# A change to a kernel

A Trainium2 kernel in raw Bass. Each change is traced through the code before it is run; then its result is given, and at the end why.

## The inputs

The reference program's inputs, by name, type and shape:

~~~text
x: float32 [16, 100, 128]
ctx_1024: float32 [16, 1444, 128]
mask_BxSxS2_ik0: int32 [16, 100, 1444]
mask_Bx1x1xS2_ik0: int32 [16, 1, 1, 1444]
L0_xattn_W: float32 [128, 128]
L0_xattn_b: float32 [128]
L0_ffn_routers: float32 [4, 128, 16]
L0_ffn_W1: float32 [16, 128, 512]
L0_ffn_W2: float32 [16, 512, 128]
L1_xattn_wq: float32 [128, 128]
L1_xattn_bq: float32 [128]
L1_xattn_wk: float32 [128, 128]
L1_xattn_bk: float32 [128]
L1_xattn_wv: float32 [128, 128]
L1_xattn_bv: float32 [128]
L1_xattn_wo: float32 [128, 128]
L1_xattn_bo: float32 [128]
L1_ffn_W_r: float32 [128, 128]
L1_ffn_W_k: float32 [128, 128]
L1_ffn_W_v: float32 [128, 128]
L1_ffn_mu_r: float32 [128]
L1_ffn_mu_k: float32 [128]
L2_xattn_wq: float32 [128, 128]
L2_xattn_bq: float32 [128]
L2_xattn_wk: float32 [128, 128]
L2_xattn_bk: float32 [128]
L2_xattn_wv: float32 [128, 128]
L2_xattn_bv: float32 [128]
L2_xattn_wo: float32 [128, 128]
L2_xattn_bo: float32 [128]
L2_ffn_router_w: float32 [128, 64]
L2_ffn_router_b: float32 [64]
L2_ffn_w1: float32 [64, 128, 32]
L2_ffn_b1: float32 [64, 32]
L2_ffn_w2: float32 [64, 32, 128]
L2_ffn_b2: float32 [64, 128]
L2_ffn_sw1: float32 [2, 128, 256]
L2_ffn_sb1: float32 [2, 256]
L2_ffn_sw2: float32 [2, 256, 128]
L2_ffn_sb2: float32 [2, 128]
L3_xattn_Wq: float32 [128, 128]
L3_xattn_bq: float32 [128]
L3_xattn_Wkv: float32 [128, 256]
L3_xattn_bkv: float32 [256]
L3_xattn_Wproj: float32 [128, 128]
L3_xattn_bproj: float32 [128]
L3_xattn_gq: float32 [8]
L3_xattn_gk: float32 [8]
L3_ffn_Wg: float32 [128, 8]
L3_ffn_W1: float32 [8, 128, 512]
L3_ffn_b1: float32 [8, 512]
L3_ffn_W2: float32 [8, 512, 128]
L3_ffn_b2: float32 [8, 128]
~~~

## The kernel

This version passes the check below. Parts that the changes do not touch are left out, as marked.

~~~python
from contextlib import ExitStack
import concourse.bass as bass
from concourse import mybir
F32 = mybir.dt.float32
F32R = mybir.dt.float32r
I32 = mybir.dt.int32
U32 = mybir.dt.uint32
ALU = mybir.AluOpType
ACT = mybir.ActivationFunctionType
X = mybir.AxisListType.X
B, SQ, D = 16, 100, 128
SK = 1444
NT = B * SQ
KT = (SK + 127) // 128
KLAST = SK - 128 * (KT - 1)
H, HD = 16, 8
GH = 4
GROUPS = H // GH
GQ = GH * SQ
TG = 4
BG = B // TG
NTG = NT // TG
# ... lines 23 to 40 left out
    def __init__(self, eng, sem, per=0):
        self.eng, self.sem, self.per, self.base, self.n = eng, sem, per, 0, 0
# ... lines 43 to 45 left out
    def done(self, ins):
        ins.then_inc(self.sem, 1)
        self.n += 1
        self.eng.wait_ge(self.sem, self.base + self.n)
class Scope:
# ... lines 51 to 61 left out
    def sb(self, name, shape, dtype=F32):
        return self.stack.enter_context(self.nc.sbuf_tensor(f"{self.tag}_{name}", shape, dtype))
# ... lines 64 to 68 left out
    def sems(self, names):
        return [self.sem(n) for n in names.split()]
# ... lines 71 to 75 left out
        block = c.block()
        @block.sync
        def _(sp):
            sp.dma_start(k.x[:, :, :], ins["x"].rearrange("b q d -> q b d")).then_inc(x_in, 16)
            sp.wait_ge(x_in, 16)
# ... lines 81 to 112 left out
        def _(dve):
            dve.wait_ge(made, 1)
            ch = Chain(dve, made)
            ch.n = 1
            ch.done(dve.tensor_reduce(k.groupmask[:, :], k.headmask[:, :].rearrange("p (g j) -> p j g", j=GH), X, ALU.add))
            ch.done(dve.tensor_reduce(k.first[:, :], k.inhead[:, :, :], X, ALU.add))
            ch.done(dve.tensor_scalar(k.negident[:, :], k.ident[0:H, 0:H], -1.0, None, ALU.mult))
# ... lines 120 to 128 left out
        block = c.block()
        if loads is not None:
            @block.sync
            def _(sp):
                loads(sp)
        @block.vector
        def _(dve):
            ch = Chain(dve, step)
            for h, s in enumerate(halves):
                ch.done(dve.tensor_reduce(total[:, s], k.x[:, s, :], X, ALU.add))
                ch.done(dve.tensor_scalar(mean[:, s], total[:, s], 1.0 / D, None, ALU.mult))
                dve.tensor_tensor(centred[:, s, :], k.x[:, s, :],
                                  mean[:, s].unsqueeze(2).to_broadcast([SQ, B // 2, D]), ALU.subtract).then_inc(centred_ready, 1)
            for h, s in enumerate(halves):
                dve.wait_ge(squared, h + 1)
                ch.done(dve.tensor_reduce(spread[:, s], square[:, s, :], X, ALU.add))
                dve.tensor_scalar(var[:, s], spread[:, s], 1.0 / D, 1e-5, ALU.mult, ALU.add).then_inc(var_ready, 1)
            for h, s in enumerate(halves):
                dve.wait_ge(std_ready, h + 1)
                ch.done(dve.reciprocal(inv[:, s], std[:, s]))
                for g in range(h * TG // 2, (h + 1) * TG // 2):
                    s = slice(g * BG, (g + 1) * BG)
                    dve.tensor_tensor(square[:, s, :], centred[:, s, :],
                                      inv[:, s].unsqueeze(2).to_broadcast([SQ, BG, D]), ALU.mult).then_inc(xn_ready, 1)
        @block.tensor
        def _(pe):
            for g in range(TG):
                pe.wait_ge(xn_ready, g + 1)
                for j in range(BG):
                    last = pe.transpose(turned[:, g, j * SQ:(j + 1) * SQ], square[:, g * BG + j, :], k.ident[0:SQ, 0:SQ])
                last.then_inc(turned_ready, 1)
        @block.scalar
        def _(act):
            act.preload_act_table(ACT.Sqrt)
            for h, s in enumerate(halves):
                act.wait_ge(centred_ready, h + 1)
                act.activation(square[:, s, :], centred[:, s, :], ACT.Square).then_inc(squared, 1)
            for h, s in enumerate(halves):
                act.wait_ge(var_ready, h + 1)
                act.activation(std[:, s], var[:, s], ACT.Sqrt).then_inc(std_ready, 1)
            for g in range(TG):
                act.wait_ge(turned_ready, g + 1)
                act.copy(k.xnT[:, g * NTG:(g + 1) * NTG], turned[:, g, 0:NTG]).then_inc(copied, 1)
def l0_attention(nc, k, m, ins):
    with Scope(nc, "l0a") as c:
        w = c.sb("w", [128, D])
        bias = c.sb("b", [128, 1])
# ... lines 176 to 180 left out
        qT = c.sb("qT", [128, B, SQ])
# ... lines 182 to 187 left out
        probs = c.sb("probs", [SQ, 2, SK])
# ... lines 189 to 193 left out
        py = c.ps("py", [128, 2, 512])
# ... lines 195 to 199 left out
        q1_ready, scored, masked, maxed, exped, turned, kept, outed, added, step = c.sems(
            "q1_ready scored masked maxed exped turned kept outed added step")
        block = c.block()
# ... lines 203 to 284 left out
        def _(act):
# ... lines 286 to 292 left out
            def turns(b, j):
                act.wait_ge(turned, b + 3)
                act.wait_ge(outed, b + 1)
                act.copy(probsT[:, j, 0:KT - 1, :],
                         ps[:, j, 0:128 * (KT - 1)].rearrange("p (t q) -> p t q", q=128)[:, :, 0:SQ]).then_inc(step, 1)
                act.copy(probsT[0:KLAST, j, KT - 1, :],
                         ps[0:KLAST, j, 128 * (KT - 1):128 * (KT - 1) + SQ]).then_inc(step, 1)
                act.wait_ge(step, 2 * b + 2)
                act.sem_inc(kept, 1)
            act.sem_inc(turned, 2)
            act.sem_inc(outed, 2)
# ... lines 304 to 313 left out
        def _(dve):
            dve.sem_inc(added, 2)
# ... lines 316 to 322 left out
            def maxes(b, h, j):
                dve.tensor_copy(q1[:, j, :], qT[:, b, :]).then_inc(q1_ready, 1)
                dve.wait_ge(mask_in[j], 16 * h + 16)
                dve.tensor_scalar(dropped[:, j, :], mask[:, j, :], -1.0, 1.0, ALU.mult, ALU.add).then_inc(masked, 1)
                dve.wait_ge(masked, b + 1)
                dve.wait_ge(scored, b + 1)
# ... lines 329 to 331 left out
                dve.tensor_reduce(negmax[:, j:j + 1], logits[:, j, :], X, ALU.max, negate=True).then_inc(maxed, 1)
            def adds(b, j):
                dve.wait_ge(exped, b + 1)
# ... lines 335 to 350 left out
PC = 2 * (HD + 1)
VC = GROUPS * PAIRS * PC
UNITS = KT * GROUPS
SPAN = 3
SLOTS = UNITS // SPAN
# ... lines 356 to 362 stand in the diff
        self.anyvalid = o.sb("anyvalid", [128, B])
def keys_values(nc, k, store, ins):
    with Scope(nc, "kv") as c:
        w = c.sb("w", [128, 3, 2, D])
        cols = c.sb("cols", [128, 4])
        eps = c.sb("eps", [128, 1])
        maskcol = c.sb("maskcol", [128, B, KT], I32)
# ... lines 370 to 376 stand in the diff
        klog = c.sb("klog", [128, 512])
        kinv = c.sb("kinv", [128, 3, 512])
        kp = c.ps("kp", [128, 3, 512])
        vp = c.ps("vp", [128, 3, 512])
        np_ = c.ps("np", [128, 2, 512])
        w_in, mask_in = c.sems("w_in mask_in")
# ... lines 383 to 390 stand in the diff
        @block.sync
        def _(sp):
            for n in (1, 2, 3):
                sp.dma_start(w[:, n - 1, 0, :], ins[f"wk{n}"]).then_inc(w_in, 16)
                sp.dma_start(w[:, n - 1, 1, :], ins[f"wv{n}"]).then_inc(w_in, 16)
                sp.dma_start(cols[:, n - 1:n], ins[f"bk{n}"]).then_inc(w_in, 16)
            sp.dma_start(cols[:, 3:4], ins["gk3"]).then_inc(w_in, 16)
            sp.dma_start(maskcol[:, :, :], ins["keymask_cols"]).then_inc(mask_in, 16)
# ... lines 399 to 407 stand in the diff
                    sp.wait_ge(v_full, 3 * i + 3)
                    sp.dma_start(ctxT[:, b % 2, 0:SK], ins["ctxT"][b + 2]).then_inc(ctx_in[b % 2], 16)
            for j in range(2):
                sp.wait_ge(k_out[j], 16 * len(ITEMS) // 2)
            for j in range(3):
                sp.wait_ge(v_out[j], 16 * B)
        @block.tensor
        def _(pe):
            pe.wait_ge(w_in, 160)
# ... lines 417 to 426 stand in the diff
                pe.wait_ge(sq_made, 3 * b + ci + 1)
                if 3 * b + ci >= 2:
                    pe.wait_ge(n_logged, 3 * b + ci - 1)
# ... lines 430 to 436 stand in the diff
                last.then_inc(v_full, 1)
            for i, (b, n) in enumerate(ITEMS):
# ... lines 439 to 449 left out
        def _(act):
            act.preload_act_table_set("natural_log_exp_and_others")
            act.wait_ge(w_in, 160)
            def high(i, n, ci):
                a, m = KCHUNKS[ci]
# ... lines 455 to 467 stand in the diff
            def inverse(b, ci):
                a, m = KCHUNKS[ci]
                q = 3 * b + ci
                act.wait_ge(n_full, q + 1)
                if q:
                    act.wait_ge(inv_made, q)
                act.activation(klog[:, 0:m], np_[:, q % 2, 0:m], ACT.Ln, bias=eps[:, 0:1]).then_inc(n_logged, 1)
                act.wait_ge(n_logged, q + 1)
                if b:
                    act.wait_ge(normal, q - 2)
                act.activation(kinv[:, ci, 0:m], klog[:, 0:m], ACT.Exp, scale=-0.5).then_inc(inv_made, 1)
            for i, (b, n) in enumerate(ITEMS):
                for ci in range(3):
                    if n < 3:
                        high(i, n, ci)
                    else:
                        raw(i, b, ci)
                for ci in range(3):
                    if n == 1:
                        act.wait_ge(v_full, 3 * i + ci + 1)
                        if ci == 0:
                            act.wait_ge(tails, 5)
# ... lines 490 to 496 stand in the diff
        def _(dve):
            ch = Chain(dve, step)
            dve.memset(ctxT[:, 0, SK:], 0.0).then_inc(tails, 1)
            dve.memset(ctxT[:, 1, SK:], 0.0).then_inc(tails, 1)
# ... lines 501 to 504 left out
            dve.sem_inc(ones_made, 2)
            dve.wait_ge(mask_in, 16)
            ch.done(dve.tensor_scalar(store.keep[:, :, :], maskcol[:, :, :], 0, None, ALU.not_equal))
            dve.tensor_reduce(anyrow[:, :], store.keep[:, :, :], X, ALU.max).then_inc(counted, 1)
            dve.wait_ge(counted, 2)
            ch.done(dve.tensor_scalar(store.anyvalid[:, :], np_[:, 0, 0:B], 1.0, None, ALU.min))
            ch.done(dve.tensor_scalar(none[:, :], store.anyvalid[:, :], -1.0, 1.0, ALU.mult, ALU.add))
            dve.tensor_tensor(store.keep[:, :, :], store.keep[:, :, :], none[:, :].unsqueeze(2).to_broadcast([128, B, KT]),
# ... lines 513 to 515 left out
            def heads(j, ci):
                return vst[:, j, 4 * ci:4 * ci + 4, :].rearrange("p t (h e) -> p (t h) e", e=HD + 1)[:, :, 0:HD]
            for i, (b, n) in enumerate(ITEMS):
# ... lines 519 to 529 stand in the diff
                            dve.wait_ge(v_out[n - 1], 16 * b)
                        from_ = vp[:, ci, :].rearrange("p (h e) -> p h e", e=HD)
                        if n == 2:
# ... lines 533 to 555 stand in the diff
    with Scope(nc, f"a{layer}") as c:
        wq = c.sb("wq", [128, D])
        wo = c.sb("wo", [128, D])
# ... lines 559 to 565 stand in the diff
        masks_in = c.sem("masks_in")
# ... lines 567 to 575 stand in the diff
            names = ["bq", "bv"] + (["gq"] if normed else [])
            for n, name in enumerate(names):
                sp.dma_start(cols[:, n:n + 1], ins[f"{name}{layer}"]).then_inc(cols_in, 16)
            sp.dma_start(wo[:, :], ins[f"wo{layer}"]).then_inc(w_in, 16)
            sp.dma_start(bo[:, :], ins[f"bo{layer}"].partition_broadcast(SQ)).then_inc(cols_in, 16)
            for b in range(2):
                load_keys(sp, b)
# ... lines 583 to 595 stand in the diff
        bound = c.sb("bound", [1, 2])
# ... lines 597 to 605 stand in the diff
            batchrow = c.sb("batchrow", [B, GQ])
# ... lines 607 to 636 stand in the diff
                at = 32 * g + (HD + 1) * j
                sp.dma_start(wo2[at:at + HD, p, :], ins[f"wo{layer}"][h * HD:(h + 1) * HD, :]).then_inc(wo_in, 16)
            for b in range(2, B):
# ... lines 640 to 648 stand in the diff
            for g in range(TG):
                pe.matmul(score[:, g * 512:g * 512 + NTG], wq[:, :], k.xnT[:, g * NTG:(g + 1) * NTG],
                          start=True, stop=True).then_inc(q_full, 1)
            if normed:
                for g in range(TG):
                    pe.wait_ge(q_ready, g + 1)
                    pe.matmul(score[:, g * 512:g * 512 + NTG], k.blockavg[:, :],
                              qsq[:, g * NTG:(g + 1) * NTG], start=True, stop=True).then_inc(q_full, 1)
# ... lines 657 to 662 left out
            def mix(b, t):
# ... lines 664 to 667 left out
                pe.wait_ge(exped, b * SLOTS + (4 * t + 3) // SPAN + 1)
                for p in range(PAIRS):
                    for g in range(GROUPS):
                        u = 4 * t + g
                        last = pe.matmul(numer[32 * g:32 * g + PC, p * 2 * SQ:(p + 1) * 2 * SQ],
# ... lines 673 to 675 left out
                                         start=(t == 0 and p == 0), stop=(t == KT - 1), skip_group_check=True)
                last.then_inc(mixed, 1)
            def maxima(b):
                j = b % 2
                if b:
                    pe.wait_ge(exped, b * SLOTS)
                    pe.wait_ge(added, b - 1)
                if masked:
                    pe.wait_ge(row_ready, b + 1)
                for h in range(H):
                    pe.wait_ge(max_free, b * H + h + 1)
# ... lines 687 to 694 stand in the diff
                    last.then_inc(max_full, 1)
                pe.wait_ge(max_free, b * H + H + 2)
                pe.transpose(misc[0:H, 0:SQ], rowmax[:, :], k.ident[0:SQ, 0:SQ]).then_inc(turned, 1)
                pe.wait_ge(shift_ready, b + 1)
            def scores(b, s, shifted):
                j, n = b % 2, b * SLOTS + s
                if n >= 2:
                    pe.wait_ge(exped, n - 1)
# ... lines 703 to 710 stand in the diff
                            last = pe.matmul(to, droprows[:, t * 128:(t + 1) * 128], batchrow[:, :], start=False, stop=True)
                last.then_inc(scored, 1)
# ... lines 713 to 720 stand in the diff
                        if b < B:
                            scores(b, s, shifted)
                        for t in range(KT):
                            at = (4 * t + 3) // SPAN + 2
                            if at == s and b < B:
                                mix(b, t)
                            if at == s + SLOTS and b:
# ... lines 728 to 738 left out
            pe.wait_ge(wo_in, 16 * H)
            pe.wait_ge(cleared, 2)
            pe.wait_ge(flag_ready, 1)
            pe.sem_inc(parted, 1)
# ... lines 743 to 748 left out
        def _(act):
            act.wait_ge(cols_in, COLS)
            if normed:
                steps = Chain(act, a_step)
                act.preload_act_table_set("natural_log_exp_and_others")
                act.wait_ge(q_free, 1)
# ... lines 755 to 761 stand in the diff
            for n in range(B * SLOTS):
                b, s = divmod(n, SLOTS)
                act.wait_ge(scored, n + 1)
                if n >= NP:
                    pb, ps_ = divmod(n - NP, SLOTS)
                    act.wait_ge(mixed, pb * KT + (ps_ * SPAN + SPAN - 1) // GROUPS + 1)
                act.activation(probs[:, n % NP, :].rearrange("p (g q) -> p g q", g=SPAN), slot_ps[:, n % 2, :, 0:GQ],
                               ACT.Exp, scale=HSCALE).then_inc(exped, 1)
        @block.vector
        def _(dve):
            steps = Chain(dve, d_step)
            dve.memset(wo2[:, :, :], 0.0).then_inc(cleared, 1)
            if normed:
                dve.memset(eps[:, :], 1e-6).then_inc(q_free, 1)
            dve.wait_ge(cols_in, COLS)
            for g in range(TG):
                s = slice(g * BG, (g + 1) * BG)
                dve.wait_ge(q_full, g + 1)
                steps.done(dve.tensor_scalar(qT[:, s, :], score[:, g * 512:g * 512 + NTG].rearrange("p (b q) -> p b q", q=SQ),
                                             cols[:, 0:1], None, ALU.add))
                if masked:
                    steps.done(dve.tensor_tensor(qT[:, s, :], qT[:, s, :],
                                                 store.anyvalid[:, s].unsqueeze(2).to_broadcast([128, BG, SQ]), ALU.mult))
                if normed:
                    dve.tensor_tensor(qsq[:, g * NTG:(g + 1) * NTG].rearrange("p (b q) -> p b q", q=SQ), qT[:, s, :], qT[:, s, :],
                                      ALU.mult).then_inc(q_ready, 1)
            if normed:
                for g in range(TG):
# ... lines 790 to 804 stand in the diff
            if masked:
                dve.wait_ge(masks_in, 16)
                steps.done(dve.memset(droprows[:, :], 0.0))
                steps.done(dve.tensor_scalar(droprows[:, 0:SK], maskrow[:, :], 0, None, ALU.not_equal))
                steps.done(dve.tensor_reduce(any16[:, :], droprows[:, 0:SK], X, ALU.max))
                steps.done(dve.tensor_scalar(any16[:, :], any16[:, :], -NEG, None, ALU.mult))
                steps.done(dve.tensor_scalar(droprows[:, 0:SK], droprows[:, 0:SK], -1.0, any16[:, 0:1], ALU.add, ALU.mult))
            dve.wait_ge(bound_full, 1)
            steps.done(dve.tensor_reduce(bound[:, 0:1], numer[0:1, 0:B * H], X, ALU.max))
            steps.done(dve.tensor_scalar(bound[:, 1:2], bound[:, 0:1], SAFE / HSCALE, -1.0, ALU.is_lt, ALU.mult))
            dve.memset(numer[:, :], 0.0).then_inc(numer_free, 1)
# ... lines 816 to 830 stand in the diff
                if masked:
                    dve.tensor_copy(batchrow[:, :], k.ident[0:B, b:b + 1].to_broadcast([B, GQ])).then_inc(row_ready, 1)
                for h in range(H):
                    dve.wait_ge(max_full, b * H + h + 1)
                    dve.tensor_reduce(rowmax[:, h:h + 1], score[0:SQ, (h % 2) * 1536:(h % 2) * 1536 + SK], X, ALU.max)\
                        .then_inc(max_free, 1)
                dve.wait_ge(turned, b + 1)
                dve.tensor_tensor(shift[:, :, :], misc[0:H, 0:SQ].unsqueeze(1).to_broadcast([H, H, SQ]),
                                  k.negident[:, :].unsqueeze(2).to_broadcast([H, H, SQ]), ALU.mult).then_inc(shift_ready, 1)
            def batches(shifted):
# ... lines 841 to 843 left out
                if shifted:
                    dve.sem_inc(max_free, 2)
                for b in range(B + 1):
# ... lines 847 to 850 left out
                    if b:
                        dve.wait_ge(mixed, b * KT)
# ... lines 853 to 856 left out
                        dve.sem_inc(numer_free, 1)
# ... lines 858 to 865 left out
            dve.sem_inc(parted, 1)
# ... lines 867 to 871 left out
def softmax_rows(dve, act_done, ch, logits, top, e, total, inv, probs, exp_ready, exped, E):
    wide = lambda a: a.unsqueeze(2).to_broadcast([SQ, B, E])
    ch.done(dve.tensor_reduce(top[:, :], logits[:, :, :], X, ALU.max))
    dve.tensor_tensor(e[:, :, :], logits[:, :, :], wide(top[:, :]), ALU.subtract).then_inc(exp_ready, 1)
    dve.wait_ge(exped, act_done)
# ... lines 877 to 888 left out
def l1_ffn(nc, k, ins):
    with Scope(nc, "f1") as c:
# ... lines 891 to 904 left out
        part = c.sb("part", [SQ, B, D])
        ps = c.ps("ps", [128, TG, 512])
        pv = c.ps("pv", [128, TG, 512])
        k_full, relued, squared, r_full, gated, v_full, step = c.sems(
            "k_full relued squared r_full gated v_full step")
        block = c.block()
# ... lines 911 to 952 left out
        def _(act):
            for g in range(TG):
                act.wait_ge(k_full, g + 1)
                act.activation(act_k[:, g * NTG:(g + 1) * NTG], ps[:, g, 0:NTG], ACT.Relu).then_inc(relued, 1)
            for g in range(TG):
                act.wait_ge(r_full, g + 1)
                act.activation(gate[:, g * BG:(g + 1) * BG, :], ps[0:SQ, g, :].rearrange("q (b d) -> q b d", d=D),
                               ACT.Sigmoid).then_inc(gated, 1)
def l2_ffn(nc, k, ins):
    with Scope(nc, "f2") as c:
# ... lines 963 to 979 left out
        logits, e, probs, left, chosen = (c.sb(n, [SQ, B, E2]) for n in "logits e probs left chosen".split())
# ... lines 981 to 988 left out
        py = c.ps("py", [128, 2, 512])
# ... lines 990 to 993 left out
        block = c.block()
        CH = HC2 + SC2
        @block.sync
        def _(sp):
            sp.wait_ge(cut, 3)
            for part in range(2):
                sp.dma_start(picker[part * E2:(part + 1) * E2, :, :].bitcast(F32), picked[:, :, :]).then_inc(picker_in, 16)
        @block.gpsimd
        def _(pool):
            band = picked[:, :, :].rearrange("e c (j f) -> e (c j) f", f=H2)
            pool.memset(picked[:, :, :], 1.0).then_inc(cut, 1)
            for n, sign in enumerate((-1, 1)):
                pool.wait_ge(cut, n + 1)
                pool.affine_select(out=band, in_=band, pattern=[[sign, E2], [0, H2]], base=0, channel_multiplier=-sign,
                                   compare_op=ALU.is_ge, fill=0.0).then_inc(cut, 1)
# ... lines 1009 to 1070 left out
        def _(pe):
# ... lines 1072 to 1093 left out
            def group(g):
# ... lines 1095 to 1107 left out
                for j in range(BG):
                    to = py[0:SQ, 0, j * D:(j + 1) * D]
# ... lines 1110 to 1129 left out
def all_experts(nc, k, experts, E, func, gates, acc):
    with Scope(nc, "f3d") as c:
# ... lines 1132 to 1135 left out
        py = c.ps("py", [128, 2, 512])
        h_full, h_ready, y_full, y_added, own_ready, step = c.sems(
            "h_full h_ready y_full y_added own_ready step")
        block = c.block()
        HALVES = E // 2
        @block.sync
        def _(sp):
            with sp.Fori(1, HALVES) as i:
                for j in range(2):
                    sp.wait_ge(y_full, TG * (2 * i + j) - TG + 2)
                    experts.load(sp, 2 * i + j, j)
# ... lines 1147 to 1183 left out
        def _(act):
            act.sem_inc(h_ready, FC)
            act.preload_act_table(func)
            def ups(e, i, j):
                act.wait_ge(w_in[j], W_IN * i + W_IN)
                for g in range(TG):
                    s = TG * e + g
                    act.wait_ge(y_full, s + 1)
                    for ci in range(FC):
                        act.wait_ge(h_full, FC * s + ci + 1)
                        act.activation(hidden[:, g % 2, ci, :], ph[:, ci, 0:NTG], func,
                                       bias=b1[:, j, ci:ci + 1]).then_inc(h_ready, 1)
            act.sem_inc(y_full, 2)
            with act.Fori(0, HALVES) as i:
                ups(2 * i, i, 0)
                ups(2 * i + 1, i, 1)
        @block.vector
        def _(dve):
            dve.sem_inc(y_added, 2)
            def adds(e, j):
                dve.tensor_copy(own[:, j, :], gates[:, :, e]).then_inc(own_ready, 1)
                dve.wait_ge(own_ready, e + 1)
                for g in range(TG):
                    s = TG * e + g
                    dve.wait_ge(y_full, s + 3)
                    for jb in range(BG):
                        b = g * BG + jb
                        dve.scalar_tensor_tensor(acc[:, b, :], py[0:SQ, g % 2, jb * D:(jb + 1) * D], own[:, j, b:b + 1],
                                                 acc[:, b, :], ALU.mult, ALU.add).then_inc(step, 1)
                    dve.wait_ge(step, s * BG + BG)
                    dve.sem_inc(y_added, 1)
            with dve.Fori(0, HALVES) as i:
                adds(2 * i, 0)
                adds(2 * i + 1, 1)
def l0_round(nc, k, m, ins, layer):
    rows_, router = m.rows, m.router
    with Scope(nc, f"f0r{layer}") as c:
        logits, e, probs, hit, onehot, pos = (c.sb(n, [SQ, B, E0]) for n in "logits e probs hit onehot pos".split())
        before = c.sb("before", [SQ, B + 1, E0])
# ... lines 1223 to 1238 left out
        py = c.ps("py", [128, 2, 512])
# ... lines 1240 to 1246 left out
        block = c.block()
# ... lines 1248 to 1251 left out
        def groups(eng, group):
# ... lines 1253 to 1257 left out
        def _(sp):
            sp.wait_ge(sorted_, 16 * B)
            for i in range(BLOCKS // GB):
                sp.dma_start(xs[:, i * GB:(i + 1) * GB, :],
                             m.sorted[i * GB * 128:(i + 1) * GB * 128, :].rearrange("(s p) d -> p s d", p=128))\
                    .then_inc(xs_in[i], 16)
            for i in range(BLOCKS // GB):
                sp.wait_ge(ys_ready, C + (i + 1) * GB)
                sp.dma_start(m.outputs[i * GB * 128:(i + 1) * GB * 128, :].rearrange("(s p) d -> p s d", p=128),
                             ys[:, i * GB:(i + 1) * GB, :]).then_inc(ys_out, 16)
        @block.gpsimd
        def _(pool):
            pool.wait_ge(slot_ready, 1)
            if layer == 0:
                pool.wait_ge(m.cleared, 16 * -(-BLOCKS * 128 // NT))
            for b in range(B):
                pool.indirect_dma_start(m.sorted, bass.IndirectOffsetOnAxis(slot[:, b:b + 1], 0),
                                        rows_[:, b, :], None).then_inc(sorted_, 16)
            pool.wait_ge(sorted_, 16 * B)
            pool.wait_ge(ys_out, 16 * (BLOCKS // GB))
            for b in range(B):
                pool.indirect_dma_start(rows_[:, b, :], None, m.outputs,
                                        bass.IndirectOffsetOnAxis(slot[:, b:b + 1], 0)).then_inc(fetched[b // BG], 16)
# ... lines 1281 to 1337 left out
        def _(act):
            act.preload_act_table(ACT.Exp)
            act.wait_ge(exp_ready, 1)
            act.activation(e[:, :, :], e[:, :, :], ACT.Exp).then_inc(exped, 1)
            act.preload_act_table(ACT.Silu)
            act.sem_inc(silued, C)
            def group(i, head, tail):
                for n in range(GB):
                    s = i * GB + n
                    act.wait_ge(up_full, s + 2)
                    act.wait_ge(down_full, s + 1)
                    act.activation(hidden[:, n % 2, :, :], ph[:, n % 2, :].rearrange("p (c q) -> p c q", q=128),
                                   ACT.Silu).then_inc(silued, 1)
            groups(act, group)
            for g in range(TG if more else 0):
                act.wait_ge(rows_turned, g + 1)
                act.copy(k.xnT[:, g * NTG:(g + 1) * NTG], ph[:, g % 2, 0:NTG]).then_inc(copied, 1)
        @block.vector
        def _(dve):
# ... lines 1357 to 1394 left out
            def keep(s, j):
# ... lines 1396 to 1426 left out
    for layer in range(L0):
# ... lines 1428 to 1439 left out
        self.weights_in, self.router_in, self.cleared = o.sems("weights_in router_in cleared")
def l3_ffn(nc, k, ins):
    with Scope(nc, "f3") as o:
        gates = o.sb("gates", [SQ, B, E3])
        experts = Experts(o, ins)
        with Scope(nc, "f3r") as c:
# ... lines 1446 to 1454 left out
            logits, e, probs, hit, one1, one2, rest, pos, before, keep, left = (
# ... lines 1456 to 1463 left out
            routed, exp_ready, exped, ones_ready, counted, gated, turned, turned_in, b2_full, step = c.sems(
# ... lines 1465 to 1490 left out
            def _(act):
                act.preload_act_table(ACT.Exp)
                act.wait_ge(exp_ready, 1)
                act.activation(e[:, :, :], e[:, :, :], ACT.Exp).then_inc(exped, 1)
                act.wait_ge(turned, 1)
                act.copy(gatesT[:, :].rearrange("e (g t) -> e g t", g=TG), pt[0:E3, :, 0:NTG]).then_inc(turned_in, 1)
# ... lines 1497 to 1543 left out
        block = c.block()
        @block.sync
        def _(sp):
            sp.dma_start(out.rearrange("b q d -> q b d"), k.x[:, :, :]).then_inc(stored, 16)
            sp.wait_ge(stored, 16)
class Shared:
    pass
def program(nc, ins, out):
    k = Shared()
    with Scope(nc, "k") as c:
# ... lines 1554 to 1558 left out
        k.groupmask = c.sb("groupmask", [128, GH])
# ... lines 1560 to 1572 left out
        store = KeyStore(nc, c)
# ... lines 1574 to 1634 left out
~~~

## The check

Each version is built for the chip and then run in the instruction-level simulator with its race detector on. The run must end, and the outputs must be finite and agree with the reference within bounds. A version can fail by a data race, a semaphore race, a deadlock, NaN or inf, wrong values, a read of memory that it has not written, or a refusal by the build. The simulator fills memory that was never written with NaN and refuses most reads of bytes that still belong to an earlier tile.

## Change 1, to the kernel above

~~~diff
--- before.py
+++ after.py
@@ -356,7 +356,7 @@
 NP = 6
 class KeyStore:
     def __init__(self, nc, o):
-        self.keys = {n: nc.dram_tensor(f"keys{n}", (B, 2, 128, SK), F32, kind="Internal").ap() for n in (1, 2, 3)}
+        self.keys = {n: nc.dram_tensor(f"keys{n}", (B, 128, SK), F32, kind="Internal").ap() for n in (1, 2, 3)}
         self.values = {n: nc.dram_tensor(f"values{n}", (B, 128, KT * VC), F32, kind="Internal").ap() for n in (1, 2, 3)}
         self.peak = o.sb("peak", [128, 3, B])
         self.keep = o.sb("keep", [128, B, KT])
@@ -370,7 +370,7 @@
         anyrow = c.sb("anyrow", [128, B])
         none = c.sb("none", [128, B])
         ctxT = c.sb("ctxT", [128, 2, KT * 128])
-        split = c.sb("split", [128, 2, 2, SK])
+        keys = c.sb("keys", [128, 2, SK])
         vst = c.sb("vst", [128, 3, KT, VC])
         kraw = c.sb("kraw", [128, SK])
         ksq = c.sb("ksq", [128, 3, 512])
@@ -383,8 +383,9 @@
         ctx_in = c.sems("ctx_in0 ctx_in1")
         k_out = c.sems("k_out0 k_out1")
         v_out = c.sems("v_out0 v_out1 v_out2")
-        k_full, k_high, k_split, v_full, v_made, ones_made, sq_made, raw_made, n_full, n_logged, inv_made = c.sems(
-            "k_full k_high k_split v_full v_made ones_made sq_made raw_made n_full n_logged inv_made")
+        v_made = c.sems("v_made0 v_made1 v_made2")
+        k_full, k_made, v_full, ones_made, sq_made, raw_made, n_full, n_logged, inv_made = c.sems(
+            "k_full k_made v_full ones_made sq_made raw_made n_full n_logged inv_made")
         counted, step, tails, normal, logged = c.sems("counted step tails normal logged")
         block = c.block()
         ITEMS = [(b, n) for b in range(B) for n in (1, 2, 3)]
@@ -399,9 +400,12 @@
             for b in range(2):
                 sp.dma_start(ctxT[:, b, 0:SK], ins["ctxT"][b]).then_inc(ctx_in[b], 16)
             for i, (b, n) in enumerate(ITEMS):
-                sp.wait_ge(k_split, 3 * i + 3)
-                sp.dma_start(store.keys[n][b].rearrange("h p s -> p h s"), split[:, i % 2, :, :]).then_inc(k_out[i % 2], 16)
-                sp.wait_ge(v_made, 3 * i + 3)
+                if n < 3:
+                    sp.wait_ge(k_made, 6 * b + 3 * n)
+                else:
+                    sp.wait_ge(normal, 3 * b + 3)
+                sp.dma_start(store.keys[n][b], keys[:, i % 2, :]).then_inc(k_out[i % 2], 16)
+                sp.wait_ge(v_made[n - 1], 3 * b + 3)
                 sp.wait_ge(ones_made, b + 3)
                 sp.dma_start(store.values[n][b], vst[:, n - 1, :, :].rearrange("p t c -> p (t c)")).then_inc(v_out[n - 1], 16)
                 if n == 3 and b + 2 < B:
@@ -417,10 +421,20 @@
             pe.wait_ge(tails, 2)
             pe.wait_ge(counted, 1)
             pe.matmul(np_[:, 0, 0:B], k.ones[:, :], anyrow[:, :], start=True, stop=True).then_inc(counted, 1)
+            def key_read(b, n, ci):
+                if n == 1:
+                    pe.wait_ge(sq_made, 3 * b - 2 + ci)
+                else:
+                    pe.wait_ge(k_made, 6 * b + 3 * (n - 2) + ci + 1)
+            def value_read(b, n, ci):
+                if n == 1:
+                    pe.wait_ge(v_made[2], 3 * b - 2 + ci)
+                else:
+                    pe.wait_ge(v_made[n - 2], 3 * b + ci + 1)
             def key(i, b, n, ci):
                 a, m = KCHUNKS[ci]
                 if i:
-                    pe.wait_ge(k_split, 3 * i - 2 + ci)
+                    key_read(b, n, ci)
                 pe.matmul(kp[:, ci, 0:m], w[:, n - 1, 0, :], ctxT[:, b % 2, a:a + m], start=True, stop=True).then_inc(k_full, 1)
             def norm(b, ci):
                 a, m = KCHUNKS[ci]
@@ -430,7 +444,7 @@
                 pe.matmul(np_[:, (3 * b + ci) % 2, 0:m], k.blockavg[:, :], ksq[:, ci, 0:m], start=True, stop=True).then_inc(n_full, 1)
             def value(i, b, n, ci):
                 if i:
-                    pe.wait_ge(v_made, 3 * i - 2 + ci)
+                    value_read(b, n, ci)
                 for t in range(4 * ci, 4 * ci + 4):
                     last = pe.matmul(vp[:, ci, (t % 4) * D:(t % 4 + 1) * D], ctxT[:, b % 2, t * 128:(t + 1) * 128],
                                      w[:, n - 1, 1, :], start=True, stop=True)
@@ -455,13 +469,13 @@
                 act.wait_ge(k_full, 3 * i + ci + 1)
                 if ci == 0 and i >= 2:
                     act.wait_ge(k_out[i % 2], 16 * (i // 2))
-                act.activation(split[:, i % 2, 0, a:a + m].bitcast(F32R), kp[:, ci, 0:m], ACT.Identity,
-                               bias=cols[:, n - 1:n]).then_inc(k_high, 1)
+                    act.wait_ge(logged, i - 1)
+                act.activation(keys[:, i % 2, a:a + m], kp[:, ci, 0:m], ACT.Identity, bias=cols[:, n - 1:n]).then_inc(k_made, 1)
             def raw(i, b, ci):
                 a, m = KCHUNKS[ci]
                 act.wait_ge(k_full, 3 * i + ci + 1)
                 if b:
-                    act.wait_ge(k_split, 3 * i - 6)
+                    act.wait_ge(normal, 3 * b - 2 + ci)
                     act.wait_ge(n_full, 3 * b - 2 + ci)
                 act.activation(kraw[:, a:a + m], kp[:, ci, 0:m], ACT.Identity, bias=cols[:, 2:3]).then_inc(raw_made, 1)
                 act.activation(ksq[:, ci, 0:m], kp[:, ci, 0:m], ACT.Square, bias=cols[:, 2:3]).then_inc(sq_made, 1)
@@ -490,7 +504,7 @@
                             if b:
                                 act.wait_ge(v_out[0], 16 * b)
                         act.copy(vst[:, 0, 4 * ci:4 * ci + 4, :].rearrange("p t (h e) -> p (t h) e", e=HD + 1)[:, :, 0:HD],
-                                 vp[:, ci, :].rearrange("p (h e) -> p h e", e=HD)).then_inc(v_made, 1)
+                                 vp[:, ci, :].rearrange("p (h e) -> p h e", e=HD)).then_inc(v_made[0], 1)
                     if n == 3:
                         inverse(b, ci)
         @block.vector
@@ -519,11 +533,6 @@
                 j = i % 2
                 for ci in range(3):
                     a, m = KCHUNKS[ci]
-                    high, low = split[:, j, 0, a:a + m], split[:, j, 1, a:a + m]
-                    if n < 3:
-                        dve.wait_ge(k_high, 3 * (i - b) + ci + 1)
-                        dve.scalar_tensor_tensor(low.bitcast(F32R), kp[:, ci, 0:m], cols[:, n - 1:n], high,
-                                                 ALU.add, ALU.subtract).then_inc(k_split, 1)
                     if n > 1:
                         dve.wait_ge(v_full, 3 * i + ci + 1)
                         if ci == 0 and b:
@@ -533,23 +542,25 @@
                             keep = store.keep[:, b, 4 * ci:4 * ci + 4]
                             dve.tensor_tensor(vst[:, 1, 4 * ci:4 * ci + 4, :].rearrange("p t (h e) -> p t h e", e=HD + 1)[:, :, :, 0:HD],
                                               vp[:, ci, :].rearrange("p (t h e) -> p t h e", t=4, e=HD),
-                                              keep.unsqueeze(2).unsqueeze(3).to_broadcast([128, 4, H, HD]), ALU.mult).then_inc(v_made, 1)
+                                              keep.unsqueeze(2).unsqueeze(3).to_broadcast([128, 4, H, HD]), ALU.mult).then_inc(v_made[1], 1)
                         else:
-                            dve.tensor_copy(heads(2, ci), from_).then_inc(v_made, 1)
+                            dve.tensor_copy(heads(2, ci), from_).then_inc(v_made[2], 1)
                     if n == 3:
                         q = 3 * b + ci
                         dve.wait_ge(inv_made, q + 1)
-                        dve.scalar_tensor_tensor(kraw[:, a:a + m], kraw[:, a:a + m], cols[:, 3:4], kinv[:, ci, 0:m],
+                        if ci == 0:
+                            dve.wait_ge(k_out[j], 16 * (i // 2))
+                            dve.wait_ge(logged, i - 1)
+                        dve.scalar_tensor_tensor(keys[:, j, a:a + m], kraw[:, a:a + m], cols[:, 3:4], kinv[:, ci, 0:m],
                                                  ALU.mult, ALU.mult).then_inc(normal, 1)
-                        dve.wait_ge(normal, q + 1)
-                        if ci == 0 and i >= 2:
-                            dve.wait_ge(k_out[j], 16 * (i // 2))
-                        ch.done(dve.tensor_copy(high.bitcast(F32R), kraw[:, a:a + m]))
-                        dve.tensor_tensor(low.bitcast(F32R), kraw[:, a:a + m], high, ALU.subtract).then_inc(k_split, 1)
                 if n == 2:
                     dve.tensor_copy(vst[:, 1, :, :].rearrange("p t (h e) -> p t h e", e=HD + 1)[:, :, :, HD],
                                     store.keep[:, b, :].unsqueeze(2).to_broadcast([128, KT, H])).then_inc(ones_made, 1)
-                dve.tensor_reduce(store.peak[:, n - 1, b:b + 1], split[:, j, 0, :], X, ALU.max,
+                if n < 3:
+                    dve.wait_ge(k_made, 6 * b + 3 * n)
+                else:
+                    dve.wait_ge(normal, 3 * b + 3)
+                dve.tensor_reduce(store.peak[:, n - 1, b:b + 1], keys[:, j, :], X, ALU.max,
                                   apply_absolute_value=True).then_inc(logged, 1)
 def heads_attention(nc, k, ins, layer, store):
     masked, normed = layer == 2, layer == 3
@@ -559,7 +570,7 @@
         wo2 = c.sb("wo2", [128, PAIRS, D])
         cols = c.sb("cols", [128, 4])
         bo = c.sb("bo", [SQ, D])
-        kstack = c.sb("kstack", [128, 2, GROUPS * SK + 128 - KLAST], F32R)
+        kT = c.sb("kT", [128, 2, KT * 128])
         v = c.sb("v", [128, 2, KT, VC])
         w_in, wo_in, cols_in, cleared = c.sems("w_in wo_in cols_in cleared")
         k_in, v_in = c.sems("k_in0 k_in1"), c.sems("v_in0 v_in1")
@@ -567,9 +578,7 @@
         maskrow = c.sb("maskrow", [B, SK], I32) if masked else None
         def load_keys(sp, b):
             j = b % 2
-            for part in range(4):
-                sp.dma_start(kstack[32 * part:32 * part + 32, j, 0:GROUPS * SK].rearrange("p (g s) -> p g s", g=GROUPS).bitcast(F32),
-                             store.keys[layer][b][part % 2].rearrange("(g p) s -> p g s", g=GROUPS)).then_inc(k_in[j], 16)
+            sp.dma_start(kT[:, j, 0:SK], store.keys[layer][b]).then_inc(k_in[j], 16)
             sp.dma_start(v[:, j, :, :].rearrange("p t c -> p (t c)"), store.values[layer][b]).then_inc(v_in[j], 16)
         def loads(sp):
             sp.dma_start(wq[:, :], ins[f"wq{layer}"]).then_inc(w_in, 16)
@@ -583,13 +592,12 @@
             if masked:
                 sp.dma_start(maskrow[:, :], ins["keymask"].rearrange("b o s -> (b o) s")).then_inc(masks_in, 16)
         layernorm(nc, k, f"ln{layer}", loads=loads)
-        qrep = c.sb("qrep", [128, GROUPS, B, SQ])
+        qT = c.sb("qT", [128, B, SQ])
         qmax = c.sb("qmax", [128, B])
         prod = c.sb("prod", [128, B])
         bvrep = c.sb("bvrep", [128, SQ])
-        qstack = c.sb("qstack", [128, 2, H, SQ], F32R)
+        qblock = c.sb("qblock", [128, 2, GH, SQ])
         probs = c.sb("probs", [128, NP, SPAN * GQ])
-        qparts = c.sb("qparts", [128, 2, NT])
         own = c.sb("own", [128, PAIRS, SQ])
         rden = c.sb("rden", [128, PAIRS, SQ])
         att = c.sb("att", [128, PAIRS, SQ])
@@ -597,9 +605,6 @@
         unsafe = c.sb("unsafe", [1, 1], I32)
         rowmax = c.sb("rowmax", [SQ, H])
         shift = k.xnT[0:H, :].rearrange("h (a q) -> h a q", q=SQ)
-        early = probs[:, :, :].rearrange("p n c -> p (n c)")
-        qT = early[:, 0:NT].rearrange("p (b q) -> p b q", q=SQ)
-        qsq = early[:, NT:2 * NT]
         if masked:
             droprows = c.sb("droprows", [B, KT * 128])
             any16 = c.sb("any16", [B, 1])
@@ -607,30 +612,23 @@
         if normed:
             eps = c.sb("eps", [128, 1])
             qlog = c.sb("qlog", [128, 512])
+            qinv = c.sb("qinv", [128, NT])
+            qsq = probs[:, :, :].rearrange("p n c -> p (n c)")[:, 0:NT]
         score = c.ps("score", [128, 2 * SPAN * 512])
         numer = c.ps("numer", [128, 512])
         misc = c.ps("misc", [128, 512])
         slot_ps = score[:, :].rearrange("p (s g c) -> p s g c", s=2, g=SPAN)
-        q_full, q_free, q_ready, q_split = c.sems("q_full q_free q_ready q_split")
-        rep_in = c.sems("rep_in0 rep_in1")
+        q_full, q_free, q_ready = c.sems("q_full q_free q_ready")
         bias_full, prod_ready, bound_full, flag_ready, parted = c.sems("bias_full prod_ready bound_full flag_ready parted")
-        scored, exped, mixed, qstack_ready = c.sems("scored exped mixed qstack_ready")
+        scored, exped, mixed, qblock_ready = c.sems("scored exped mixed qblock_ready")
         numer_free, own_ready, den_full, att_ready, y_full, added = c.sems(
             "numer_free own_ready den_full att_ready y_full added")
         max_full, max_free, turned, shift_ready, row_ready = c.sems("max_full max_free turned shift_ready row_ready")
         d_step, f_step, a_step, m_step = c.sems("d_step f_step a_step m_step")
         block = c.block()
         COLS = 16 * (3 + (1 if normed else 0))
-        def replicate(eng, groups, done):
-            for part, n in enumerate((0, 0, 1, 1)):
-                if part in (0, 2):
-                    eng.wait_ge(q_split, n + 1)
-                for g in groups:
-                    eng.dma_start(qrep[32 * part:32 * part + 32, g, :, :].rearrange("p b q -> p (b q)"),
-                                  qparts[32 * g:32 * g + 32, n, :]).then_inc(done, 16)
         @block.sync
         def _(sp):
-            replicate(sp, range(2, GROUPS), rep_in[1])
             sp.wait_ge(cleared, 1)
             for h in range(H):
                 g, p, j = h // GH, h % GH // 2, h % 2
@@ -640,9 +638,6 @@
                 sp.wait_ge(scored, (b - 1) * SLOTS)
                 sp.wait_ge(mixed, (b - 1) * KT)
                 load_keys(sp, b)
-        @block.gpsimd
-        def _(pool):
-            replicate(pool, range(0, 2), rep_in[0])
         @block.tensor
         def _(pe):
             pe.wait_ge(w_in, 32)
@@ -687,8 +682,8 @@
                     g = h // GH
                     for a, m in KCHUNKS:
                         at = (h % 2) * 1536 + a
-                        last = pe.matmul(score[0:SQ, at:at + m], qstack[:, j, h, :],
-                                         kstack[:, j, g * SK + a:g * SK + a + m], start=True, stop=not masked)
+                        last = pe.matmul(score[0:SQ, at:at + m], qblock[32 * g:32 * g + 32, j, h % GH, :],
+                                         kT[32 * g:32 * g + 32, j, a:a + m], start=True, stop=not masked)
                         if masked:
                             last = pe.matmul(score[0:SQ, at:at + m], batchrow[:, 0:SQ], droprows[:, a:a + m],
                                              start=False, stop=True)
@@ -703,8 +698,8 @@
                 for i in range(SPAN):
                     t, g = divmod(s * SPAN + i, GROUPS)
                     to = slot_ps[:, n % 2, i, 0:GQ]
-                    last = pe.matmul(to, kstack[:, j, g * SK + t * 128:g * SK + (t + 1) * 128],
-                                     qstack[:, j, g * GH:(g + 1) * GH, :], start=True, stop=not shifted)
+                    last = pe.matmul(to, kT[32 * g:32 * g + 32, j, t * 128:(t + 1) * 128],
+                                     qblock[32 * g:32 * g + 32, j, :, :], start=True, stop=not shifted)
                     if shifted:
                         last = pe.matmul(to, k.ones[0:H, :], shift[:, g * GH:(g + 1) * GH, :], start=False, stop=not masked)
                         if masked:
@@ -713,8 +708,8 @@
             def batches(shifted):
                 for b in range(B + 1):
                     if b < B:
-                        pe.wait_ge(k_in[b % 2], 64 * (b // 2) + 64)
-                        pe.wait_ge(qstack_ready, b + 1)
+                        pe.wait_ge(k_in[b % 2], 16 * (b // 2) + 16)
+                        pe.wait_ge(qblock_ready, b + 1)
                         if shifted:
                             maxima(b)
                     for s in range(SLOTS):
@@ -755,7 +750,7 @@
                 for g in range(TG):
                     act.wait_ge(q_full, TG + g + 1)
                     steps.done(act.activation(qlog[:, 0:NTG], score[:, g * 512:g * 512 + NTG], ACT.Ln, bias=eps[:, 0:1]))
-                    act.activation(qparts[:, 0, g * NTG:(g + 1) * NTG], qlog[:, 0:NTG], ACT.Exp, scale=-0.5).then_inc(q_free, 1)
+                    act.activation(qinv[:, g * NTG:(g + 1) * NTG], qlog[:, 0:NTG], ACT.Exp, scale=-0.5).then_inc(q_free, 1)
                     act.wait_ge(q_free, g + 2)
             else:
                 act.preload_act_table(ACT.Exp)
@@ -790,15 +785,12 @@
                     s = slice(g * BG, (g + 1) * BG)
                     dve.wait_ge(q_free, g + 2)
                     steps.done(dve.scalar_tensor_tensor(qT[:, s, :], qT[:, s, :], cols[:, 2:3],
-                                                        qparts[:, 0, g * NTG:(g + 1) * NTG].rearrange("p (b q) -> p b q", q=SQ),
+                                                        qinv[:, g * NTG:(g + 1) * NTG].rearrange("p (b q) -> p b q", q=SQ),
                                                         ALU.mult, ALU.mult))
-            dve.tensor_copy(qparts[:, 0, :].bitcast(F32R), early[:, 0:NT]).then_inc(q_split, 1)
-            dve.wait_ge(q_split, 1)
-            dve.tensor_tensor(qparts[:, 1, :].bitcast(F32R), early[:, 0:NT], qparts[:, 0, :], ALU.subtract).then_inc(q_split, 1)
             dve.tensor_copy(bvrep[:, :], cols[:, 1:2].to_broadcast([128, SQ])).then_inc(prod_ready, 1)
             steps.done(dve.tensor_reduce(qmax[:, :], qT[:, :, :], X, ALU.max, apply_absolute_value=True))
             dve.tensor_tensor(prod[:, :], qmax[:, :], store.peak[:, layer - 1, :], ALU.mult).then_inc(prod_ready, 1)
-            dve.memset(kstack[:, :, GROUPS * SK:].bitcast(F32), 0.0).then_inc(cleared, 1)
+            dve.memset(kT[:, :, SK:], 0.0).then_inc(cleared, 1)
             dve.wait_ge(bias_full, 1)
             steps.done(dve.tensor_tensor(bo[:, :], bo[:, :], misc[0:SQ, 0:D], ALU.add))
             steps.done(dve.tensor_tensor(k.x[:, :, :], k.x[:, :, :], bo[:, :].unsqueeze(1).to_broadcast([SQ, B, D]), ALU.add))
@@ -816,15 +808,11 @@
             dve.tensor_scalar(unsafe[:, :], bound[:, 1:2], 1.0, None, ALU.add).then_inc(flag_ready, 1)
             def block_queries(b):
                 j = b % 2
-                if b == 0:
-                    for n in range(2):
-                        dve.wait_ge(rep_in[n], 128)
                 if b >= 2:
                     dve.wait_ge(scored, (b - 1) * SLOTS)
-                dve.tensor_tensor(qstack[:, j, :, :].rearrange("p (g j) q -> p g j q", j=GH),
-                                  qrep[:, :, b, :].unsqueeze(2).to_broadcast([128, GROUPS, GH, SQ]),
-                                  k.groupmask[:, :].unsqueeze(1).unsqueeze(3).to_broadcast([128, GROUPS, GH, SQ]),
-                                  ALU.mult).then_inc(qstack_ready, 1)
+                dve.tensor_tensor(qblock[:, j, :, :], qT[:, b, :].unsqueeze(1).to_broadcast([128, GH, SQ]),
+                                  k.groupmask[:, :].unsqueeze(2).to_broadcast([128, GH, SQ]),
+                                  ALU.mult).then_inc(qblock_ready, 1)
             def maxima(b):
                 if b:
                     dve.wait_ge(scored, b * SLOTS)
~~~

### Trace

1. Hunks in order.
   - `store.keys` loses its half axis and becomes (B,128,SK).
   - `split` becomes `keys` [128,2,SK].
   - `v_made` becomes three semaphores; `k_high`/`k_split` become `k_made`.
   - The sp stores wait on `k_made` or `normal`, then on `v_made[n-1]`.
   - PE gets `key_read` and `value_read`.
   - ACT `high` writes `keys` and adds a `logged` wait; `raw` waits on `normal`.
   - DVE drops the low halves, writes normalized keys straight into `keys`, and waits before the peak reduce.
   - In attention, `kstack` becomes `kT` [128,2,1536], `qrep`/`qstack`/`qparts` become `qT`/`qblock`/`qinv`, and `qsq` aliases `probs`.
   - `replicate` and the gpsimd block go.
   - Score and maxima matmuls contract 32 partitions at 32*g, and `k_in` counts by 16.

2. `k_made` values. Only ACT increments it, three times for n=1 and three for n=2. After (b,1) it is 6b+3, after (b,2) 6b+6. The wait `6 * b + 3 * n` gives 3 and 6 at b=0, 51 and 54 at b=8, 93 and 96 at b=15. These match.

3. Can PE overwrite `kp[:, ci]` too early?
   - For n=2 the last reader is `high` of (b,1), chunk ci, increment 6b+ci+1; the formula gives that.
   - For n=3 it is 6b+3+ci+1, also given.
   - For n=1 the last readers are the two activations of `raw` at b-1. `sq_made` reaches 3(b-1)+ci+1 = 3b-2+ci on the second. The Trainium skill's TensorE page says ScalarE is strict FIFO, so the first read is behind the same increment.

4. `value_read`. Item (b,1) follows (b-1,3), so `v_made[2]` >= 3b-2+ci; (b,2) needs `v_made[0]` 3b+ci+1; (b,3) needs `v_made[1]` 3b+ci+1. ACT increments [0], DVE [1] and [2], so each semaphore has one incrementing engine. sp's `3 * b + 3` is the full three chunks.

5. Reuse of `keys[:, i%2]`.
   - Item i follows item i-2, whose store is number i//2 of its parity. i=2 waits for 16, i=3 for 16, i=25 for 192, i=47 for 368. Final total is 24 stores, 384, equal to `16 * len(ITEMS) // 2`.
   - The peak reduce of i-2 is increment i-1 of `logged`. ACT waits for it in `high`, DVE before its n=3 write; for i=2 that is 1, the reduce of item 0.
   - Only one store per parity can be in flight, since item i cannot be written before store i-2 has fully arrived. No mixed 16s.

6. `kraw`: DVE reads chunk ci of b-1 at `normal` 3b-2+ci, exactly what `raw` waits for. The write of `kinv` still waits `normal, q - 2`, which is 3b+ci-2. The removed `k_split` wait guarded only reads that no longer exist. DVE reads `kraw` after `inv_made`, issued later on ACT's FIFO than `raw`.

7. Do the new waits form a cycle?
   - ACT at (b,2) needs `logged` 3b, the reduce of (b-1,3). That needs `normal` 3b, hence `inverse(b-1)`, earlier on ACT.
   - DVE at (b,3) needs store (b,1); sp reaches it after finishing (b-1,3) and needs `k_made` 6b+3, all earlier work.
   - PE's item loop is left out. Its `key_read` and `value_read` waits ask for reads of item i-1, and ACT's `logged` wait reaches only item i-2, so these new waits make no back edge.

8. Peak reduce: for n<3 all three chunks are in by `k_made` 6b+3n; for n=3 DVE waits its own `normal` 3b+3. The three chunks cover 0:SK, so no NaN is read.

9. Transfer shapes: `keys[:, i%2, :]` is [128,1444] to DRAM [128,1444], and the load is the same into `kT[:, j, 0:SK]`. One load per batch adds 16, and PE waits 16*(b//2)+16: 16,16,32,32. Reload of b waits `scored` (b-1)*SLOTS, which covers every read of b-2; maxima for b-2 precede those scores in the queue.

10. The pad `kT[:, :, SK:]` is 92 columns. The t=11 tile reads 1408:1536. DVE memsets the pad with the second `cleared` increment, and `pe.wait_ge(cleared, 2)` stands at the end of PE's setup. The first increment, for `wo2`, is on the same engine.

11. Query side.
    - `qT` is written under `steps.done`, so `block_queries(0)` reads completed data.
    - Groupmask[p,j] sums headmask over g, selecting heads with h%4=j. On partitions 32g..32g+31 this leaves the eight rows of head 4g+j, the same heads as `kT[32g:32g+32]`.
    - Broadcast shapes are all [128,4,100]. Contracting 32 rows gives the right dot product, column order (j,q), 400 columns. For maxima, `h % GH` picks j.
    - Rewriting `qblock[:, j]` at b=2 waits `scored` SLOTS, after batch 0.

12. With `replicate` gone, is `score` still free when scores begin? `qblock_ready` follows DVE's reads of the projection. In the normed case DVE also waits `q_free` up to 5, after every Ln and Exp. So banks are released. `qsq` in `probs` columns 0:1600 is read by PE before the first `scored`, and ACT writes probs only after that. `qinv` is written before each `q_free` and read after it.

13. Legality of row tiles: K=32 at 0, 32, 64, 96 are allowed starts, both operands start together, both are fp32, and outputs of 400 or at most 512 columns fit a bank. In `scores` the three adjacent matmuls use different row tiles but different banks (i = 0,1,2). Slot n+2 reuses banks only after `exped` n+1. The one `scored` increment is on the last matmul, and matmuls complete in order.

14. Shifted branch: after `kT[32g...]` a matmul with `k.ones[0:H]` (row tile 0) accumulates into the same bank, and for layer 2 `batchrow` does likewise in maxima. The PSUM page warns that two row tiles writing one bank at once collide on the chip. This is a real hardware exposure for g>0. It runs only when `unsafe` is set by the bound test; neither the data nor whether the simulator models this overlap is visible. It stays open as risk.

15. Space: in attention, 46.9 KB of `kstack`, 25.6 KB of `qrep` and two of 12.8 KB leave, while 12.3, 6.4, 3.2 and up to 6.4 KB arrive. In `keys_values` the buffer halves. No growth. Printed lines hold no remaining use of `early`, `q_split` or `split`; the left-out ones cannot be checked.

16. Weighing: semaphore counts, buffer reuse and head algebra close on the ordinary path. The riskiest new access is the n=3 DVE write into `keys`, closed by `dve.wait_ge(k_out[j], 16 * (i // 2))` and `dve.wait_ge(logged, i - 1)`. The remaining doubt is the row-tile overlap of the shifted branch. The forecast is a pass.

Verdict before the run: it passes the check (chance of passing: 86 in 100).

### Result

The version passed the check.

## Why change 1 passed

A near version failed with a semaphore race:

~~~text
SemaphoreRace: DVE (I-8561) increments semaphore 112:kv_v_made from 3 to 4 and is not ordered after PE (I-6534)'s wait for it >= 2, which can be met by Activation (I-7680) (incremented it to 2) and also by this update: on hardware the wait may pass after either.
~~~

From that version to this one (the hunks that bear on the fault; one other is left out):

~~~diff
--- before.py
+++ after.py
@@ -384,6 +384,7 @@
         k_out = c.sems("k_out0 k_out1")
         v_out = c.sems("v_out0 v_out1 v_out2")
-        k_full, k_made, v_full, v_made, ones_made, sq_made, raw_made, n_full, n_logged, inv_made = c.sems(
-            "k_full k_made v_full v_made ones_made sq_made raw_made n_full n_logged inv_made")
+        v_made = c.sems("v_made0 v_made1 v_made2")
+        k_full, k_made, v_full, ones_made, sq_made, raw_made, n_full, n_logged, inv_made = c.sems(
+            "k_full k_made v_full ones_made sq_made raw_made n_full n_logged inv_made")
         counted, step, tails, normal, logged = c.sems("counted step tails normal logged")
         block = c.block()
@@ -400,7 +401,10 @@
                 sp.dma_start(ctxT[:, b, 0:SK], ins["ctxT"][b]).then_inc(ctx_in[b], 16)
             for i, (b, n) in enumerate(ITEMS):
-                sp.wait_ge(k_made, 3 * i + 3)
+                if n < 3:
+                    sp.wait_ge(k_made, 6 * b + 3 * n)
+                else:
+                    sp.wait_ge(normal, 3 * b + 3)
                 sp.dma_start(store.keys[n][b], keys[:, i % 2, :]).then_inc(k_out[i % 2], 16)
-                sp.wait_ge(v_made, 3 * i + 3)
+                sp.wait_ge(v_made[n - 1], 3 * b + 3)
                 sp.wait_ge(ones_made, b + 3)
                 sp.dma_start(store.values[n][b], vst[:, n - 1, :, :].rearrange("p t c -> p (t c)")).then_inc(v_out[n - 1], 16)
@@ -418,8 +422,18 @@
             pe.wait_ge(counted, 1)
             pe.matmul(np_[:, 0, 0:B], k.ones[:, :], anyrow[:, :], start=True, stop=True).then_inc(counted, 1)
+            def key_read(b, n, ci):
+                if n == 1:
+                    pe.wait_ge(sq_made, 3 * b - 2 + ci)
+                else:
+                    pe.wait_ge(k_made, 6 * b + 3 * (n - 2) + ci + 1)
+            def value_read(b, n, ci):
+                if n == 1:
+                    pe.wait_ge(v_made[2], 3 * b - 2 + ci)
+                else:
+                    pe.wait_ge(v_made[n - 2], 3 * b + ci + 1)
             def key(i, b, n, ci):
                 a, m = KCHUNKS[ci]
                 if i:
-                    pe.wait_ge(k_made, 3 * i - 2 + ci)
+                    key_read(b, n, ci)
                 pe.matmul(kp[:, ci, 0:m], w[:, n - 1, 0, :], ctxT[:, b % 2, a:a + m], start=True, stop=True).then_inc(k_full, 1)
             def norm(b, ci):
@@ -431,5 +445,5 @@
             def value(i, b, n, ci):
                 if i:
-                    pe.wait_ge(v_made, 3 * i - 2 + ci)
+                    value_read(b, n, ci)
                 for t in range(4 * ci, 4 * ci + 4):
                     last = pe.matmul(vp[:, ci, (t % 4) * D:(t % 4 + 1) * D], ctxT[:, b % 2, t * 128:(t + 1) * 128],
@@ -490,5 +505,5 @@
                                 act.wait_ge(v_out[0], 16 * b)
                         act.copy(vst[:, 0, 4 * ci:4 * ci + 4, :].rearrange("p t (h e) -> p (t h) e", e=HD + 1)[:, :, 0:HD],
-                                 vp[:, ci, :].rearrange("p (h e) -> p h e", e=HD)).then_inc(v_made, 1)
+                                 vp[:, ci, :].rearrange("p (h e) -> p h e", e=HD)).then_inc(v_made[0], 1)
                     if n == 3:
                         inverse(b, ci)
@@ -528,21 +543,22 @@
                             dve.tensor_tensor(vst[:, 1, 4 * ci:4 * ci + 4, :].rearrange("p t (h e) -> p t h e", e=HD + 1)[:, :, :, 0:HD],
                                               vp[:, ci, :].rearrange("p (t h e) -> p t h e", t=4, e=HD),
-                                              keep.unsqueeze(2).unsqueeze(3).to_broadcast([128, 4, H, HD]), ALU.mult).then_inc(v_made, 1)
+                                              keep.unsqueeze(2).unsqueeze(3).to_broadcast([128, 4, H, HD]), ALU.mult).then_inc(v_made[1], 1)
                         else:
-                            dve.tensor_copy(heads(2, ci), from_).then_inc(v_made, 1)
+                            dve.tensor_copy(heads(2, ci), from_).then_inc(v_made[2], 1)
                     if n == 3:
                         q = 3 * b + ci
                         dve.wait_ge(inv_made, q + 1)
-                        if ci == 0 and i >= 2:
+                        if ci == 0:
                             dve.wait_ge(k_out[j], 16 * (i // 2))
+                            dve.wait_ge(logged, i - 1)
                         dve.scalar_tensor_tensor(keys[:, j, a:a + m], kraw[:, a:a + m], cols[:, 3:4], kinv[:, ci, 0:m],
                                                  ALU.mult, ALU.mult).then_inc(normal, 1)
-                        dve.wait_ge(normal, q + 1)
-                        dve.sem_inc(k_made, 1)
                 if n == 2:
                     dve.tensor_copy(vst[:, 1, :, :].rearrange("p t (h e) -> p t h e", e=HD + 1)[:, :, :, HD],
                                     store.keep[:, b, :].unsqueeze(2).to_broadcast([128, KT, H])).then_inc(ones_made, 1)
                 if n < 3:
-                    dve.wait_ge(k_made, 3 * i + 3)
+                    dve.wait_ge(k_made, 6 * b + 3 * n)
+                else:
+                    dve.wait_ge(normal, 3 * b + 3)
                 dve.tensor_reduce(store.peak[:, n - 1, b:b + 1], keys[:, j, :], X, ALU.max,
                                   apply_absolute_value=True).then_inc(logged, 1)
~~~

Moving the value readers to one semaphore for each `n` is the delicate place. `vp[:, ci, :]` is read by ACT for n=1 and by DVE for n=2 and n=3, and PE may refill it only after the right reader.

In the near version all of them increment one `v_made`. For item 1, chunk 1, PE waits `3 * i - 2 + ci` = 2. ACT's copies for item 0 give 1, 2 and 3, and DVE's first multiply for item 1 takes 3 to 4 in the reported run. That multiply needs only `v_full` >= 4, which PE posts from chunk 0 before reaching its wait for 2. DVE could therefore raise the count from 1 to 2 while ACT still reads chunk 1. This matches the message: "incremented it to 2) and also by this update". The rule behind the message: a wait must not be satisfiable by an increment that is ordered neither after the wait nor after the increments that the wait counted.

Here ACT increments only `v_made[0]` and DVE only `[1]` and `[2]`. `pe.wait_ge(v_made[n - 2], 3 * b + ci + 1)` asks item 1, chunk 1 for `v_made[0]` >= 2, which ACT alone can supply. `k_made` was shared in the same way through `dve.sem_inc(k_made, 1)`. It now belongs to ACT, and n=3 uses `sq_made` and `normal`. That no near-version race on `k_made` was reported first settles nothing about it: not run.

The trace in hindsight. The forecast was right. Step 4 decided it: each of the three `v_made` semaphores has one incrementing engine, and step 2 says the same of `k_made`. The closing step instead ranked the n=3 write into `keys` as riskiest, though the near version's message concerns `v_made`. One sentence of step 6 is false, without effect on the forecast: the removed `k_split` wait in `raw` did not guard only reads that no longer exist. It also ordered ACT's rewrite of `kraw` after the read by the normalizing `scalar_tensor_tensor`, which remains and is now covered by `act.wait_ge(normal, 3 * b - 2 + ci)`. Step 8 rested on the unprinted `KCHUNKS`, and step 7 on an unprinted PE item loop. The pass settles the cycle doubt of step 7 and the left-out uses of old names in step 15 for the simulated build. The row-tile overlap in step 14 remains a risk for the chip wherever the shifted branch runs: the printed lines do not show whether it ran, and the simulator judges only the branch that ran.

To carry over. When one semaphore counts reads made by different engines, check for each wait whether the later engine's increment can arrive while the earlier engine's is still missing; separate semaphores per engine with recounted thresholds close it.
